# A change to a kernel

A Trainium2 kernel in raw Bass. Each change is traced through the code before it is run; then its result is given, and at the end why.

## The inputs

From the reference program:

~~~python
kernel_name = 'mk_flamingo_gated_d1_seqx_r8_45d129'
~~~

The reference program's inputs, by name, type and shape:

~~~text
x: float32 [2, 256, 256]
ctx_512: float32 [2, 512, 64]
g_xattn: float32 [1]
g_ffn: float32 [1]
L0_xattn_Wq: float32 [2048, 256]
L0_xattn_w_kc_q: float32 [16, 128, 192]
L0_xattn_w_kc_kv: float32 [16, 128, 64]
L0_xattn_W_qr: float32 [16, 192, 64]
L0_xattn_W_kr: float32 [16, 64, 64]
L0_xattn_Wo: float32 [256, 2048]
L0_ffn_gate_w: float32 [64, 256]
L0_ffn_gu_w: float32 [64, 128, 256]
L0_ffn_dp_w: float32 [64, 256, 64]
L0_ffn_sh_gate_w: float32 [64, 256]
L0_ffn_sh_up_w: float32 [64, 256]
L0_ffn_sh_down_w: float32 [256, 64]
L0_ffn_sh_gate1_w: float32 [1, 256]
~~~

## The kernel

This version passes the check below.

~~~python
from contextlib import ExitStack
import concourse.bass as bass
from concourse import mybir
from concourse.alu_op_type import AluOpType as ALU
F32 = mybir.dt.float32
F32R = mybir.dt.float32r
ACT = mybir.ActivationFunctionType
AX = mybir.AxisListType.X
P = 128
B, S, DIM = 2, 256, 256
L, DC = 512, 64
H, HK, CQ, R = 16, 128, 192, 64
E, EI, TOPK = 64, 64, 8
LN_EPS = 1e-5
TOK = B * S
NT = TOK // P
NC = DIM // P
NS = S // P
NL = L // P
HP = H // 2
QH = CQ // 2
TILES = B * 2 * NS
EP = E // 2
NP = EP + 1
W1COLS = 2 * 2 * (R + HK)
W2COLS = DC + 2 * DIM
W3COLS = 2 * (DC + DIM)
GU = NC * 2 * P
FW = GU + DIM
RING = 4
CI, CC, CS, CZ = 0, P, P + NL * DC, P + 2 * NL * DC
CONSTS = CZ + E
def gated_cross_attention_moe(nc, x, ctx, consts, gains, w_fold_r, w_fold_a, w_fold_b, gate_w, shared_gate1, w_experts, out):
    with ExitStack() as stack:
        def sb(name, shape, dt=F32):
            return stack.enter_context(nc.sbuf_tensor(name, shape, dt))
        def sem(name):
            return stack.enter_context(nc.semaphore(name))
        bank = [stack.enter_context(nc.psum_tensor(f"bank{i}", [P, 512], F32)) for i in range(8)]
        x_sb = sb("x_sb", [P, NT, DIM])
        ctx_sb = sb("ctx_sb", [P, B, NL, DC])
        con = sb("con", [P, CONSTS])
        gain_raw = sb("gain_raw", [P, 2])
        gain = sb("gain", [P, 2])
        eps = sb("eps", [P, 1])
        gate_raw = sb("gate_raw", [P, NC, E])
        gate_hl = sb("gate_hl", [P, NC, 2, E], F32R)
        g1_raw = sb("g1_raw", [P, NC, P])
        g1_hi = sb("g1_hi", [P, NC, P], F32R)
        g1_lo = sb("g1_lo", [P, NC, P], F32R)
        stats = sb("stats", [P, NT, 6])
        meanvar = sb("meanvar", [P, NT, 2])
        stdev = sb("stdev", [P, NT])
        rstd = sb("rstd", [P, NT])
        normed = sb("normed", [P, NT, DIM])
        nT_hi = sb("nT_hi", [P, NC, TOK], F32R)
        nT_lo = sb("nT_lo", [P, NC, TOK], F32R)
        kv = sb("kv", [P, B * NL, 2, DC])
        rot = sb("rot", [P, B * NL, DC])
        K_hi = sb("K_hi", [P, B, L], F32R)
        K_lo = sb("K_lo", [P, B, L], F32R)
        raw_r = sb("raw_r", [QH, W1COLS])
        raw_a = sb("raw_a", [P, W2COLS])
        raw_b = sb("raw_b", [P, W3COLS])
        rT = sb("rT", [P, HK])
        foldF = sb("foldF", [P, 2, DC])
        A_hi = sb("A_hi", [P, NC, P], F32R)
        A_lo = sb("A_lo", [P, NC, P], F32R)
        Bout = sb("Bout", [P, HP, DIM])
        Q = [sb(f"Q{h}", [P, TOK], F32R) for h in range(2)]
        nmax = sb("nmax", [P, TILES])
        rsum = sb("rsum", [P, TILES])
        rinv = sb("rinv", [P, TILES])
        prob = [sb(f"prob{i}", [P, L]) for i in range(4)]
        probT = [[sb(f"probT{b}{h}", [P, NL, S]) for h in range(2)] for b in range(B)]
        ctxT = sb("ctxT", [P, HP, TOK])
        x1 = sb("x1", [P, NT, DIM])
        logit = sb("logit", [P, NT, E])
        top8 = sb("top8", [P, NT, TOPK])
        cut = sb("cut", [P, NT, E])
        shifted = sb("shifted", [P, NT, E])
        chosen = sb("chosen", [P, NT, E])
        expl = sb("expl", [P, NT, E])
        picked = sb("picked", [P, NT, E])
        psumw = sb("psumw", [P, NT])
        pinv = sb("pinv", [P, NT])
        route = sb("route", [P, NT, E])
        routeT = sb("routeT", [P, TOK], F32R)
        ffn_raw = [sb(f"ffn_raw{i}", [P, FW]) for i in range(RING)]
        ffn_hi = [sb(f"ffn_hi{i}", [P, FW], F32R) for i in range(RING)]
        ffn_lo = [sb(f"ffn_lo{i}", [P, FW], F32R) for i in range(RING)]
        pick = [sb(f"pick{i}", [P, P], F32R) for i in range(RING)]
        act_g = [sb(f"act_g{i}", [P, TOK]) for i in range(2)]
        shared_g = sb("shared_g", [P, TOK])
        gu = [sb(f"gu{i}", [P, TOK]) for i in range(2)]
        weighted = [sb(f"weighted{i}", [P, TOK]) for i in range(2)]
        in_hi = [sb(f"in_hi{i}", [P, TOK], F32R) for i in range(2)]
        in_lo = [sb(f"in_lo{i}", [P, TOK], F32R) for i in range(2)]
        outT = sb("outT", [P, NC, TOK])
        fin = sb("fin", [P, NT, DIM])
        ident = con[:, CI:CI + P]
        cos = con[:, CC:CC + NL * DC].rearrange("p (l d) -> p l d", l=NL)
        sin = con[:, CS:CS + NL * DC].rearrange("p (l d) -> p l d", l=NL)
        stacked = con[:, CZ:CZ + E]
        names = """x_loaded ctx_loaded con_loaded raw_r_loaded raw_a_loaded raw_b_loaded small_loaded out_stored
            eps_set stat1 mv1 sd1 rstd1 norm1 xT1 xhi1 xlo1
            rope_cos rope_sin rope_done kT_made k_hi k_lo
            rT_made rT_copied F_made F_copied A_made A_hi_made A_lo_made B_made B_copied
            q_made q_hi q_lo scored max_made exp_made inv_made normalised transposed probT_copied
            attended ctx_copied gain_made gain_done
            out_made x1_made stat2 mv2 sd2 rstd2 norm2 xT2 xhi2 xlo2
            gate_hi gate_lo g1_split g1_rest logits_made logits_copied top_made cut_made shift_made chosen_made expl_made
            picked_made sum_made pinv_made route_made routeT_made routeT_hi routeT_lo
            w_hi w_lo pick_made gate_mm up_mm weight_mm silu_made shared_g_made gu_made weighted_made in_hi_made
            in_ready down_mm outT_copied outT_t fin_made""".split()
        s = {n: sem(n) for n in names}
        ffn_loaded = [sem(f"ffn_loaded{i}") for i in range(RING)]
        block = stack.enter_context(nc.Block())
        wr_r = w_fold_r.rearrange("t p n -> p t n")
        wa_r = w_fold_a.rearrange("t p n -> p t n")
        wb_r = w_fold_b.rearrange("t p n -> p t n")
        wf_r = w_experts.rearrange("t p n -> p t n")
        def tile_of(i):
            return i // NS % B, i // (B * NS), i % NS
        def dyn(ap3, t):
            return ap3[:, bass.ds(t, 1), :].rearrange("p a n -> p (a n)")
        @block.sync
        def _(sp):
            def load_r(t):
                sp.dma_start(raw_r[:, :], dyn(wr_r, t)).then_inc(s["raw_r_loaded"], 16)
            def load_a(t):
                sp.dma_start(raw_a[:, :], dyn(wa_r, t)).then_inc(s["raw_a_loaded"], 16)
            def load_b(t):
                sp.dma_start(raw_b[:, :], dyn(wb_r, t)).then_inc(s["raw_b_loaded"], 16)
            sp.dma_start(x_sb[:, :, :], x).then_inc(s["x_loaded"], 16)
            load_r(0)
            load_a(0)
            sp.dma_start(con[:, :], consts).then_inc(s["con_loaded"], 16)
            sp.dma_start(ctx_sb[:, :, :, :], ctx).then_inc(s["ctx_loaded"], 16)
            load_b(0)
            sp.dma_start(gain_raw[:, :], gains).then_inc(s["small_loaded"], 16)
            sp.dma_start(gate_raw[:, :, :], gate_w).then_inc(s["small_loaded"], 16)
            sp.dma_start(g1_raw[:, :, :], shared_gate1).then_inc(s["small_loaded"], 16)
            for q in range(RING):
                sp.dma_start(ffn_raw[q][:, :], dyn(wf_r, q)).then_inc(ffn_loaded[q], 16)
            with sp.Fori(1, HP) as t:
                sp.wait_ge(s["rT_made"], t)
                load_r(t)
                sp.wait_ge(s["A_made"], t)
                load_a(t)
                sp.wait_ge(s["B_made"], t)
                load_b(t)
            with sp.Fori(0, (NP - 1 - RING) // RING) as u:
                for j in range(RING):
                    sp.wait_ge(s["w_lo"], u * RING + j + 1)
                    sp.dma_start(ffn_raw[j][:, :], dyn(wf_r, u * RING + j + RING)).then_inc(ffn_loaded[j], 16)
            for q in range(NP - 1 - (NP - 1) % RING, NP):
                sp.wait_ge(s["w_lo"], q - RING + 1)
                sp.dma_start(ffn_raw[q % RING][:, :], wf_r[:, q, :]).then_inc(ffn_loaded[q % RING], 16)
            for tt in range(NT):
                sp.wait_ge(s["fin_made"], tt + 1)
                sp.dma_start(out[:, tt, :], fin[:, tt, :]).then_inc(s["out_stored"], 16)
            sp.wait_ge(s["out_stored"], 16 * NT)
        @block.gpsimd
        def _(pool):
            def split_lo(slot, q):
                pool.wait_ge(s["w_hi"], q + 1)
                nc.gpsimd.tensor_tensor(ffn_lo[slot][:, :], ffn_raw[slot][:, :], ffn_hi[slot][:, :].bitcast(F32),
                                        ALU.subtract).then_inc(s["w_lo"], 1)
            pool.wait_ge(s["small_loaded"], 48)
            pool.wait_ge(s["gate_hi"], 1)
            nc.gpsimd.tensor_tensor(gate_hl[:, :, 1, :], gate_raw[:, :, :], gate_hl[:, :, 0, :].bitcast(F32),
                                    ALU.subtract).then_inc(s["gate_lo"], 1)
            pool.wait_ge(s["g1_split"], 1)
            nc.gpsimd.tensor_tensor(g1_lo[:, :, :], g1_raw[:, :, :], g1_hi[:, :, :].bitcast(F32),
                                    ALU.subtract).then_inc(s["g1_rest"], 1)
            for q in range(2):
                split_lo(q, q)
            with pool.Fori(0, (NP - 1) // RING - 1) as u:
                for j in range(RING):
                    split_lo((2 + j) % RING, u * RING + j + 2)
            for q in range(NP - 1 - RING + 2, NP):
                split_lo(q % RING, q)
        @block.scalar
        def _(act):
            def copy(dst, src, done):
                nc.scalar.activation(dst, src, ACT.Copy).then_inc(s[done], 1)
            act.wait_ge(s["mv1"], NT)
            nc.scalar.activation(stdev[:, :], meanvar[:, :, 1], ACT.Sqrt, bias=eps[:, 0:1]).then_inc(s["sd1"], 1)
            act.preload_act_table(ACT.Exp)
            def fold_hi(t):
                act.wait_ge(s["A_made"], t + 1)
                copy(A_hi[:, :, :], bank[6][:, 0:NC * P].rearrange("p (c n) -> p c n", c=NC), "A_hi_made")
            def split_nT_hi(tt, b, made, done):
                act.wait_ge(s[made], tt + 1)
                copy(nT_hi[:, :, tt * P:(tt + 1) * P], bank[b][:, 0:NC * P].rearrange("p (c n) -> p c n", c=NC), done)
            for b in range(B):
                act.wait_ge(s["kT_made"], b + 1)
                copy(K_hi[:, b, :], bank[b][:, :], "k_hi")
            for tt in range(NT):
                split_nT_hi(tt, 2 + tt % 2, "xT1", "xhi1")
            fold_hi(0)
            def q_hi(t, h):
                act.wait_ge(s["q_made"], t + 1)
                copy(Q[h][0:DC, :], bank[5][DC * h:DC * h + DC, :], "q_hi")
            for h in range(2):
                q_hi(0, h)
            act.wait_ge(s["small_loaded"], 48)
            copy(gate_hl[:, :, 0, :], gate_raw[:, :, :], "gate_hi")
            copy(g1_hi[:, :, :], g1_raw[:, :, :], "g1_split")
            nc.scalar.activation(gain[:, :], gain_raw[:, :], ACT.Tanh).then_inc(s["gain_done"], 1)
            def exponentials(t, i):
                act.wait_ge(s["max_made"], t * TILES + i + 1)
                nc.scalar.activation(prob[i % 4][:, :], bank[i % 2][:, :], ACT.Exp, bias=nmax[:, i:i + 1],
                                     accum_out=rsum[:, i:i + 1]).then_inc(s["exp_made"], 1)
            def copy_probT(t, i):
                b, h, sc = tile_of(i)
                act.wait_ge(s["transposed"], t * TILES + i + 1)
                copy(probT[b][h][:, :, sc * P:(sc + 1) * P], bank[2 + i % 2][:, :].rearrange("p (l n) -> p l n", l=NL),
                     "probT_copied")
            def copy_ctx(t, b):
                act.wait_ge(s["attended"], t * B + b + 1)
                copy(dyn(ctxT[:, :, b * S:(b + 1) * S], t), bank[4][:, 0:S], "ctx_copied")
            def pair(t, first, last):
                for i in range(TILES):
                    if i == 6 and not last:
                        q_hi(t + 1, 0)
                    exponentials(t, i)
                    if i >= 2:
                        copy_probT(t, i - 2)
                    elif not first:
                        copy_probT(t - 1, TILES + i - 2)
                    if not first and i == 0:
                        q_hi(t, 1)
                    if not first and i in (1, 4):
                        copy_ctx(t - 1, i // 4)
                    if not last:
                        if i == 2:
                            fold_hi(t + 1)
            pair(0, True, False)
            with act.Fori(1, HP - 1) as t:
                pair(t, False, False)
            pair(HP - 1, False, True)
            copy_probT(HP - 1, TILES - 2)
            copy_ctx(HP - 1, 0)
            copy_probT(HP - 1, TILES - 1)
            copy_ctx(HP - 1, 1)
            def weights_hi(slot, q):
                act.wait_ge(ffn_loaded[slot], (q // RING) * 16 + 16)
                copy(ffn_hi[slot][:, :], ffn_raw[slot][:, :], "w_hi")
            weights_hi(0, 0)
            weights_hi(1, 1)
            for tt in range(NT):
                act.wait_ge(s["mv2"], tt + 1)
                nc.scalar.activation(stdev[:, tt:tt + 1], meanvar[:, tt, 1:2], ACT.Sqrt,
                                     bias=eps[:, 0:1]).then_inc(s["sd2"], 1)
                if tt:
                    split_nT_hi(tt - 1, 4 + (tt - 1) % 2, "xT2", "xhi2")
            act.preload_act_table(ACT.Exp)
            split_nT_hi(NT - 1, 4 + (NT - 1) % 2, "xT2", "xhi2")
            act.wait_ge(s["shift_made"], 1)
            nc.scalar.activation(expl[:, :, :], shifted[:, :, :], ACT.Exp).then_inc(s["expl_made"], 1)
            act.wait_ge(s["weight_mm"], 1)
            nc.scalar.activation(shared_g[:, :], bank[4][:, :], ACT.Sigmoid).then_inc(s["shared_g_made"], 1)
            act.preload_act_table(ACT.Silu)
            def silu(j, q, first=False):
                act.wait_ge(s["gate_mm"], q + 1)
                if not first:
                    act.wait_ge(s["gu_made"], q - 1)
                nc.scalar.activation(act_g[j % 2][:, :], bank[j % 2][:, :], ACT.Silu).then_inc(s["silu_made"], 1)
            def make_pick(slot, q):
                src = stacked[:, bass.ds((q - 1) * 2, 2)]
                nc.scalar.activation(pick[slot][:, :].rearrange("p (e n) -> p e n", e=2),
                                     src.unsqueeze(2).to_broadcast([P, 2, EI]), ACT.Copy).then_inc(s["pick_made"], 1)
            def ffn_pair(j, q):
                silu(j, q)
            silu(0, 0, first=True)
            act.wait_ge(s["routeT_made"], 1)
            copy(routeT[0:E, :], bank[3][0:E, :], "routeT_hi")
            make_pick(1, 1)
            make_pick(2, 2)
            weights_hi(2, 2)
            def step(j, q, ahead=True):
                silu(j, q)
                if ahead:
                    act.wait_ge(s["down_mm"], q - 1)
                    slot = (j + 2) % RING
                    act.wait_ge(ffn_loaded[slot], ((j + 2) // RING) * 16 + (q - j) * (16 // RING) + 16)
                    copy(ffn_hi[slot][:, :], ffn_raw[slot][:, :], "w_hi")
                    make_pick(slot, q + 2)
            silu(1, 1, first=True)
            act.wait_ge(ffn_loaded[3], 16)
            copy(ffn_hi[3][:, :], ffn_raw[3][:, :], "w_hi")
            make_pick(3, 3)
            for j in range(2, RING):
                step(j, j)
            step(RING, RING)
            with act.Fori(1, (NP - 1) // RING - 1) as u:
                for j in range(1, RING + 1):
                    step(j, u * RING + j)
            for q in range(NP - RING, NP):
                step((q - 1) % RING + 1 if False else q, q, ahead=q + 2 < NP)
            for c in range(NC):
                act.wait_ge(s["down_mm"], NP)
                if c == 0:
                    copy(outT[:, c, :], bank[6 + c][:, :], "outT_copied")
        @block.vector
        def _(dve):
            v = nc.vector
            def hold(name, n):
                dve.wait_ge(s[name], n)
            v.memset(eps[:, :], LN_EPS).then_inc(s["eps_set"], 1)
            hold("x_loaded", 16)
            for tt in range(NT):
                v.bn_stats(stats[:, tt, :], x_sb[:, tt, :]).then_inc(s["stat1"], 1)
            for tt in range(NT):
                hold("stat1", tt + 1)
                v.bn_aggr(meanvar[:, tt, :], stats[:, tt, :]).then_inc(s["mv1"], 1)
            hold("sd1", 1)
            v.reciprocal(rstd[:, :], stdev[:, :]).then_inc(s["rstd1"], 1)
            hold("rstd1", 1)
            for tt in range(NT):
                v.tensor_scalar(normed[:, tt, :], x_sb[:, tt, :], meanvar[:, tt, 0:1], rstd[:, tt:tt + 1],
                                ALU.subtract, ALU.mult).then_inc(s["norm1"], 1)
            hold("con_loaded", 16)
            hold("ctx_loaded", 16)
            half = DC // 2
            for b in range(B):
                rows = slice(b * NL, (b + 1) * NL)
                v.tensor_tensor(rot[:, rows, 0:half], ctx_sb[:, b, :, half:DC], sin[:, :, 0:half],
                                ALU.mult).then_inc(s["rope_sin"], 1)
                v.tensor_tensor(rot[:, rows, half:DC], ctx_sb[:, b, :, 0:half], sin[:, :, half:DC],
                                ALU.mult).then_inc(s["rope_sin"], 1)
                v.tensor_tensor(kv[:, rows, 0, :], ctx_sb[:, b, :, :], cos, ALU.mult).then_inc(s["rope_cos"], 1)
            for b in range(B):
                rows = slice(b * NL, (b + 1) * NL)
                hold("rope_sin", 2 * b + 2)
                hold("rope_cos", b + 1)
                v.tensor_tensor(kv[:, rows, 1, :], kv[:, rows, 0, :], rot[:, rows, :], ALU.add)
                v.tensor_tensor(kv[:, rows, 0, :], kv[:, rows, 0, :], rot[:, rows, :],
                                ALU.add).then_inc(s["rope_done"], 1)
            def copy_rT(t):
                hold("rT_made", t + 1)
                v.tensor_copy(rT[:, :], bank[6][:, 0:HK]).then_inc(s["rT_copied"], 1)
            def copy_F(t):
                hold("F_made", t + 1)
                v.tensor_copy(foldF[:, 0, :], bank[6][:, 0:DC]).then_inc(s["F_copied"], 1)
                v.tensor_copy(foldF[:, 1, :], bank[7][:, 0:DC]).then_inc(s["F_copied"], 1)
            def copy_B(t):
                hold("B_made", t + 1)
                v.tensor_copy(dyn(Bout, t), bank[7][:, 0:DIM]).then_inc(s["B_copied"], 1)
            def fold_lo(t):
                hold("A_hi_made", t + 1)
                v.tensor_tensor(A_lo[:, :, :], bank[6][:, 0:NC * P].rearrange("p (c n) -> p c n", c=NC),
                                A_hi[:, :, :].bitcast(F32), ALU.subtract).then_inc(s["A_lo_made"], 1)
            def q_lo(t, h):
                hold("q_hi", 2 * t + h + 1)
                v.tensor_tensor(Q[h][DC:P, :], bank[5][DC * h:DC * h + DC, :], Q[h][0:DC, :].bitcast(F32),
                                ALU.subtract).then_inc(s["q_lo"], 1)
            def split_nT_lo(tt, b, hi, done):
                hold(hi, tt + 1)
                v.tensor_tensor(nT_lo[:, :, tt * P:(tt + 1) * P],
                                bank[b][:, 0:NC * P].rearrange("p (c n) -> p c n", c=NC),
                                nT_hi[:, :, tt * P:(tt + 1) * P].bitcast(F32), ALU.subtract).then_inc(s[done], 1)
            copy_rT(0)
            copy_F(0)
            for b in range(B):
                hold("k_hi", b + 1)
                v.tensor_tensor(K_lo[:, b, :], bank[b][:, :], K_hi[:, b, :].bitcast(F32),
                                ALU.subtract).then_inc(s["k_lo"], 1)
            for tt in range(NT):
                split_nT_lo(tt, 2 + tt % 2, "xhi1", "xlo1")
            fold_lo(0)
            for h in range(2):
                q_lo(0, h)
            copy_B(0)
            def row_max(t, i):
                hold("scored", t * TILES + i + 1)
                v.tensor_reduce(nmax[:, i:i + 1], bank[i % 2][:, :], AX, ALU.max, negate=True).then_inc(s["max_made"], 1)
            def invert(t, i):
                hold("exp_made", t * TILES + i + 1)
                v.reciprocal(rinv[:, i:i + 1], rsum[:, i:i + 1]).then_inc(s["inv_made"], 1)
            def normalise(t, i):
                hold("inv_made", t * TILES + i + 1)
                v.tensor_scalar(prob[i % 4][:, :], prob[i % 4][:, :], rinv[:, i:i + 1], None,
                                ALU.mult).then_inc(s["normalised"], 1)
            def pair(t, first, last):
                for i in range(TILES):
                    row_max(t, i)
                    if i:
                        normalise(t, i - 1)
                    elif not first:
                        normalise(t - 1, TILES - 1)
                        q_lo(t, 1)
                    if not last:
                        if i == 0:
                            copy_rT(t + 1)
                        if i == 1:
                            copy_F(t + 1)
                        if i == 3:
                            fold_lo(t + 1)
                        if i == 6:
                            q_lo(t + 1, 0)
                        if i == 7:
                            copy_B(t + 1)
                    invert(t, i)
            pair(0, True, False)
            with dve.Fori(1, HP - 1) as t:
                pair(t, False, False)
            pair(HP - 1, False, True)
            normalise(HP - 1, TILES - 1)
            hold("gain_done", 1)
            for tt in range(NT):
                hold("out_made", tt + 1)
                v.scalar_tensor_tensor(out=x1[:, tt, :], in0=bank[tt % 2][:, 0:DIM], scalar=gain[:, 0:1],
                                       in1=x_sb[:, tt, :], op0=ALU.mult, op1=ALU.add).then_inc(s["x1_made"], 1)
                hold("x1_made", tt + 1)
                v.bn_stats(stats[:, tt, :], x1[:, tt, :]).then_inc(s["stat2"], 1)
                hold("stat2", tt + 1)
                v.bn_aggr(meanvar[:, tt, :], stats[:, tt, :]).then_inc(s["mv2"], 1)
                hold("sd2", tt + 1)
                v.reciprocal(rstd[:, tt:tt + 1], stdev[:, tt:tt + 1]).then_inc(s["rstd2"], 1)
                hold("rstd2", tt + 1)
                v.tensor_scalar(normed[:, tt, :], x1[:, tt, :], meanvar[:, tt, 0:1], rstd[:, tt:tt + 1],
                                ALU.subtract, ALU.mult).then_inc(s["norm2"], 1)
                if tt:
                    split_nT_lo(tt - 1, 4 + (tt - 1) % 2, "xhi2", "xlo2")
            split_nT_lo(NT - 1, 4 + (NT - 1) % 2, "xhi2", "xlo2")
            hold("logits_made", 1)
            v.tensor_copy(logit[:, :, :], bank[2][:, 0:NT * E].rearrange("p (t e) -> p t e", t=NT))\
                .then_inc(s["logits_copied"], 1)
            hold("logits_copied", 1)
            for tt in range(NT):
                v.max(top8[:, tt, :], logit[:, tt, :]).then_inc(s["top_made"], 1)
            hold("top_made", NT)
            v.tensor_tensor(shifted[:, :, :], logit[:, :, :], top8[:, :, 0:1].to_broadcast([P, NT, E]),
                            ALU.subtract).then_inc(s["shift_made"], 1)
            for tt in range(NT):
                v.match_replace(cut[:, tt, :], top8[:, tt, :], logit[:, tt, :], -3.0e38).then_inc(s["cut_made"], 1)
            hold("cut_made", NT)
            v.tensor_tensor(chosen[:, :, :], cut[:, :, :], logit[:, :, :], ALU.not_equal).then_inc(s["chosen_made"], 1)
            hold("chosen_made", 1)
            hold("expl_made", 1)
            v.tensor_tensor(picked[:, :, :], expl[:, :, :], chosen[:, :, :], ALU.mult).then_inc(s["picked_made"], 1)
            hold("picked_made", 1)
            v.tensor_reduce(psumw[:, :], picked[:, :, :], AX, ALU.add).then_inc(s["sum_made"], 1)
            hold("sum_made", 1)
            v.reciprocal(pinv[:, :], psumw[:, :]).then_inc(s["pinv_made"], 1)
            hold("pinv_made", 1)
            v.tensor_tensor(route[:, :, :], picked[:, :, :], pinv[:, :].unsqueeze(2).to_broadcast([P, NT, E]),
                            ALU.mult).then_inc(s["route_made"], 1)
            def inner(j, q, first=False, weight=None):
                hold("silu_made", q + 1)
                hold("up_mm", q + 1)
                v.tensor_tensor(gu[j % 2][:, :], act_g[j % 2][:, :], bank[2 + j % 2][:, :],
                                ALU.mult).then_inc(s["gu_made"], 1)
                if weight is None:
                    hold("weight_mm", q + 1)
                hold("gu_made", q + 1)
                v.tensor_tensor(weighted[j % 2][:, :], gu[j % 2][:, :],
                                bank[4 + j % 2][:, :] if weight is None else weight, ALU.mult)\
                    .then_inc(s["weighted_made"], 1)
                if not first:
                    hold("down_mm", q - 1)
                hold("weighted_made", q + 1)
                v.tensor_copy(in_hi[j % 2][:, :], weighted[j % 2][:, :]).then_inc(s["in_hi_made"], 1)
                hold("in_hi_made", q + 1)
                v.tensor_tensor(in_lo[j % 2][:, :], weighted[j % 2][:, :], in_hi[j % 2][:, :].bitcast(F32),
                                ALU.subtract).then_inc(s["in_ready"], 1)
            hold("shared_g_made", 1)
            inner(0, 0, first=True, weight=shared_g[:, :])
            hold("routeT_hi", 1)
            v.tensor_tensor(routeT[E:2 * E, :], bank[3][0:E, :], routeT[0:E, :].bitcast(F32),
                            ALU.subtract).then_inc(s["routeT_lo"], 1)
            inner(1, 1, first=True)
            for q in range(2, RING + 1):
                inner(q, q)
            with dve.Fori(1, (NP - 1) // RING) as u:
                for j in range(1, RING + 1):
                    inner(j, u * RING + j)
            hold("down_mm", NP)
            v.tensor_copy(outT[:, 1, :], bank[7][:, :]).then_inc(s["outT_copied"], 1)
            for tt in range(NT):
                hold("outT_t", tt + 1)
                v.scalar_tensor_tensor(out=fin[:, tt, :], in0=bank[tt][:, 0:DIM], scalar=gain[:, 1:2],
                                       in1=x1[:, tt, :], op0=ALU.mult, op1=ALU.add).then_inc(s["fin_made"], 1)
        @block.tensor
        def _(pe):
            mm = nc.tensor.matmul
            def hold(name, n):
                pe.wait_ge(s[name], n)
            def fold_r(t):
                hold("raw_r_loaded", t * 16 + 16)
                for c in range(2):
                    for h in range(2):
                        at = (2 * h + c) * (R + HK)
                        last = mm(bank[6][R * h:R * h + R, 0:HK], raw_r[:, at:at + R], raw_r[:, at + R:at + R + HK],
                                  start=(c == 0), stop=(c == 1))
                last.then_inc(s["rT_made"], 1)
            def fold_f(t, b_free=None):
                hold("rT_copied", t + 1)
                hold("raw_a_loaded", t * 16 + 16)
                if b_free is not None:
                    hold("B_copied", b_free)
                for h in range(2):
                    last = mm(bank[6 + h][:, 0:DC], rT[R * h:R * h + R, :], raw_a[R * h:R * h + R, 0:DC],
                              start=True, stop=True)
                last.then_inc(s["F_made"], 1)
            def fold_a(t):
                hold("F_copied", 2 * t + 2)
                for h in range(2):
                    for c in range(NC):
                        at = DC + h * DIM + c * P
                        last = mm(bank[6][:, c * P + h * DC:c * P + (h + 1) * DC], raw_a[:, at:at + P],
                                  foldF[:, h, :], start=True, stop=True)
                last.then_inc(s["A_made"], 1)
            def fold_b(t):
                hold("raw_b_loaded", t * 16 + 16)
                for h in range(2):
                    at = h * (DC + DIM)
                    last = mm(bank[7][DC * h:DC * h + DC, 0:DIM], raw_b[:, at:at + DC],
                              raw_b[:, at + DC:at + DC + DIM], start=True, stop=True)
                last.then_inc(s["B_made"], 1)
            parts = [(A_hi, nT_hi, c) for c in range(NC)] + [(A_hi, nT_lo, c) for c in range(NC)] \
                + [(A_lo, nT_hi, c) for c in range(NC)]
            def queries(t, which):
                if which == 0:
                    hold("A_hi_made", t + 1)
                    hold("A_lo_made", t + 1)
                for n in range(3 * which, 3 * which + 3):
                    w, y, c = parts[n]
                    last = mm(bank[5][:, :], w[:, c, :], y[:, c, :], start=(n == 0), stop=(n == 5))
                if which:
                    last.then_inc(s["q_made"], 1)
            fold_r(0)
            fold_f(0)
            hold("con_loaded", 16)
            for b in range(B):
                hold("rope_done", b + 1)
                for c in range(NL):
                    last = nc.tensor.transpose(bank[b][:, c * P:(c + 1) * P],
                                               kv[:, b * NL + c, :, :].rearrange("p a d -> p (a d)"), ident)
                last.then_inc(s["kT_made"], 1)
            def transpose_normed(tt, b, norm, done):
                hold(norm, tt + 1)
                for c in range(NC):
                    last = nc.tensor.transpose(bank[b][:, c * P:(c + 1) * P], normed[:, tt, c * P:(c + 1) * P], ident)
                last.then_inc(s[done], 1)
            for tt in range(NT):
                if tt >= 2:
                    hold("xlo1", tt - 1)
                transpose_normed(tt, 2 + tt % 2, "norm1", "xT1")
            fold_a(0)
            hold("xlo1", NT)
            queries(0, 0)
            queries(0, 1)
            fold_b(0)
            hold("k_lo", B)
            def scores(t, i):
                b, h, sc = tile_of(i)
                if i % (B * NS) == 0:
                    hold("q_lo", 2 * t + h + 1)
                rows = slice(b * S + sc * P, b * S + (sc + 1) * P)
                mm(bank[i % 2][:, :], Q[h][:, rows], K_hi[:, b, :], start=True, stop=False)
                mm(bank[i % 2][:, :], Q[h][:, rows], K_lo[:, b, :], start=False, stop=True).then_inc(s["scored"], 1)
            def transposes(t, i, free=True):
                if free:
                    hold("probT_copied", t * TILES + i - 1)
                hold("normalised", t * TILES + i + 1)
                for c in range(NL):
                    last = nc.tensor.transpose(bank[2 + i % 2][:, c * P:(c + 1) * P], prob[i % 4][:, c * P:(c + 1) * P],
                                               ident)
                last.then_inc(s["transposed"], 1)
            def attend(t, b):
                if b:
                    hold("ctx_copied", t * B + 1)
                hold("probT_copied", t * TILES + B * NS + (b + 1) * NS)
                for c in range(NL):
                    for h in range(2):
                        last = mm(bank[4][DC * h:DC * h + DC, 0:S], kv[:, b * NL + c, 0, :], probT[b][h][:, c, :],
                                  start=(c == 0), stop=(c == NL - 1))
                last.then_inc(s["attended"], 1)
            def pair(t, first, last):
                for i in range(TILES):
                    if not first or i >= 2:
                        hold("exp_made", t * TILES + i - 1)
                    scores(t, i)
                    if i >= 2:
                        transposes(t, i - 2, free=not first or i >= 4)
                    elif not first:
                        transposes(t - 1, TILES + i - 2)
                    if not first:
                        if i == 0:
                            attend(t - 1, 0)
                        if i == 3:
                            attend(t - 1, 1)
                        if i == 6:
                            hold("ctx_copied", t * B)
                    if not last:
                        if i == 0:
                            fold_r(t + 1)
                        if i == 1:
                            fold_f(t + 1, t + 1)
                        if i == 2:
                            fold_a(t + 1)
                        if i == 4:
                            queries(t + 1, 0)
                        if i == 5:
                            queries(t + 1, 1)
                        if i == 6:
                            fold_b(t + 1)
            pair(0, True, False)
            with pe.Fori(1, HP - 1) as t:
                pair(t, False, False)
            pair(HP - 1, False, True)
            transposes(HP - 1, TILES - 2)
            attend(HP - 1, 0)
            transposes(HP - 1, TILES - 1)
            hold("B_copied", HP)
            for tt in range(NT):
                if tt == 1:
                    attend(HP - 1, 1)
                hold("ctx_copied", (HP - 1) * B + tt // NS + 1)
                if tt >= 2:
                    hold("x1_made", tt - 1)
                for p in range(HP):
                    last = mm(bank[tt % 2][:, 0:DIM], ctxT[:, p, tt * P:(tt + 1) * P], Bout[:, p, :],
                              start=(p == 0), stop=(p == HP - 1))
                last.then_inc(s["out_made"], 1)
                if tt:
                    if tt >= 3:
                        hold("xlo2", tt - 2)
                    transpose_normed(tt - 1, 4 + (tt - 1) % 2, "norm2", "xT2")
            hold("xlo2", NT - 2)
            transpose_normed(NT - 1, 4 + (NT - 1) % 2, "norm2", "xT2")
            hold("xlo2", NT)
            hold("gate_lo", 1)
            for tt in range(NT):
                rows = slice(tt * P, (tt + 1) * P)
                n = 0
                for c in range(NC):
                    for y, g in ((nT_hi, 0), (nT_hi, 1), (nT_lo, 0)):
                        last = mm(bank[2][:, tt * E:(tt + 1) * E], y[:, c, rows], gate_hl[:, c, g, :],
                                  start=(n == 0), stop=(n == 3 * NC - 1))
                        n += 1
            last.then_inc(s["logits_made"], 1)
            def three_parts(dst, hi, lo, done):
                n = 0
                for c in range(NC):
                    for w, y in ((hi(c), nT_hi), (hi(c), nT_lo), (lo(c), nT_hi)):
                        last = mm(dst, w, y[:, c, :], start=(n == 0), stop=(n == 3 * NC - 1))
                        n += 1
                last.then_inc(s[done], 1)
            def gate_up(j, q, free=True):
                slot = j % RING
                hold("w_lo", q + 1)
                for k, (b, done, used) in enumerate(((j % 2, "gate_mm", "silu_made"), (2 + j % 2, "up_mm", "gu_made"))):
                    if free:
                        hold(used, q - 1)
                    three_parts(bank[b][:, :],
                                lambda c: ffn_hi[slot][:, (2 * c + k) * P:(2 * c + k + 1) * P],
                                lambda c: ffn_lo[slot][:, (2 * c + k) * P:(2 * c + k + 1) * P], done)
            def weight(j, q, free=True):
                hold("pick_made", q)
                if free:
                    hold("weighted_made", q - 1)
                mm(bank[4 + j % 2][:, :], pick[j % RING][:, :], routeT[:, :], start=True,
                   stop=True).then_inc(s["weight_mm"], 1)
            def down(j, q, first=False, last_pair=False):
                hold("in_ready", q + 1)
                slot = j % RING
                for c in range(NC):
                    rows = slice(GU + c * P, GU + (c + 1) * P)
                    for n, (w, y) in enumerate(((ffn_hi, in_hi), (ffn_hi, in_lo), (ffn_lo, in_hi))):
                        last = mm(bank[6 + c][:, :], w[slot][:, rows], y[j % 2][:, :], start=(first and n == 0),
                                  stop=(last_pair and n == 2), skip_group_check=True)
                last.then_inc(s["down_mm"], 1)
            hold("logits_copied", 1)
            hold("g1_rest", 1)
            three_parts(bank[4][:, :], lambda c: g1_hi[:, c, :], lambda c: g1_lo[:, c, :], "weight_mm")
            gate_up(0, 0, free=False)
            for tt in range(NT):
                hold("route_made", 1)
                last = nc.tensor.transpose(bank[3][0:E, tt * P:(tt + 1) * P], route[:, tt, :], ident)
            last.then_inc(s["routeT_made"], 1)
            hold("routeT_lo", 1)
            gate_up(1, 1, free=False)
            weight(1, 1, free=False)
            down(0, 0, first=True)
            for q in range(2, RING + 1):
                gate_up(q, q)
                weight(q, q)
                down(q - 1, q - 1)
            with pe.Fori(1, (NP - 1) // RING) as u:
                for j in range(1, RING + 1):
                    gate_up(j, u * RING + j)
                    weight(j, u * RING + j)
                    down(j - 1, u * RING + j - 1)
            down(NP - 1, NP - 1, last_pair=True)
            hold("outT_copied", 2)
            hold("in_ready", NP)
            for tt in range(NT):
                for c in range(NC):
                    last = nc.tensor.transpose(bank[tt][:, c * P:(c + 1) * P], outT[:, c, tt * P:(tt + 1) * P], ident)
                last.then_inc(s["outT_t"], 1)
def kernel(x, ctx_512, g_xattn, g_ffn, L0_xattn_Wq, L0_xattn_w_kc_q, L0_xattn_w_kc_kv, L0_xattn_W_qr, L0_xattn_W_kr,
           L0_xattn_Wo, L0_ffn_gate_w, L0_ffn_gu_w, L0_ffn_dp_w, L0_ffn_sh_gate_w, L0_ffn_sh_up_w, L0_ffn_sh_down_w,
           L0_ffn_sh_gate1_w):
    import numpy as np
    import concourse.bacc as bacc
    from concourse.bass_utils import run_bass_kernel_spmd
    (x, ctx_512, g_xattn, g_ffn, Wq, kcq, kckv, Wqr, Wkr, Wo, gate, gu, dp, shg, shu, shd, shg1) = [
        np.asarray(a) for a in (x, ctx_512, g_xattn, g_ffn, L0_xattn_Wq, L0_xattn_w_kc_q, L0_xattn_w_kc_kv,
                                L0_xattn_W_qr, L0_xattn_W_kr, L0_xattn_Wo, L0_ffn_gate_w, L0_ffn_gu_w, L0_ffn_dp_w,
                                L0_ffn_sh_gate_w, L0_ffn_sh_up_w, L0_ffn_sh_down_w, L0_ffn_sh_gate1_w)]
    f32 = np.float32
    freq = f32(1.0) / f32(10000.0) ** (np.arange(0, DC, 2, dtype=f32) / f32(DC))
    angle = np.arange(L, dtype=f32)[:, None] * freq[None, :]
    cos = np.repeat(np.cos(angle), 2, axis=-1)
    sin = np.repeat(np.sin(angle), 2, axis=-1)
    sin = np.concatenate([-sin[:, :DC // 2], sin[:, DC // 2:]], axis=-1)
    rows = lambda a: a.reshape(NL, P, DC).transpose(1, 0, 2).reshape(P, NL * DC)
    consts = np.concatenate([np.eye(P, dtype=f32), rows(cos), rows(sin),
                             np.concatenate([np.eye(E, dtype=f32)] * 2)], axis=1).astype(f32)
    x_in = x.reshape(NT, P, DIM).transpose(1, 0, 2)
    ctx_in = ctx_512.reshape(B, NL, P, DC).transpose(2, 0, 1, 3)
    gains = np.broadcast_to(np.concatenate([g_xattn, g_ffn])[None, :], (P, 2))
    fq = np.concatenate([Wqr, kcq.transpose(0, 2, 1)], axis=2)
    fq = fq.reshape(HP, 2, 2, QH, R + HK).transpose(0, 3, 1, 2, 4).reshape(HP, QH, W1COLS)
    by_pair = lambda a: a.reshape(HP, 2, HK, -1).transpose(0, 2, 1, 3).reshape(HP, HK, -1)
    fa = np.concatenate([Wkr.transpose(0, 2, 1).reshape(HP, P, DC), by_pair(Wq.reshape(H, HK, DIM))], axis=2)
    fb = by_pair(np.concatenate([kckv, Wo.T.reshape(H, HK, DIM)], axis=2))
    by_chunk = lambda a: a.T.reshape(NC, P, -1).transpose(1, 0, 2)
    gate_in = by_chunk(gate)
    g1_in = np.broadcast_to(by_chunk(shg1), (P, NC, P))
    gu_sh = np.zeros((2, 2, EI, DIM), f32)
    gu_sh[0, 0], gu_sh[1, 0] = shg, shu
    gu_all = gu.reshape(EP, 2, 2, EI, DIM).transpose(0, 2, 1, 3, 4)
    gu_all = np.concatenate([gu_sh[None], gu_all]).reshape(NP, 2, P, NC, P).transpose(0, 4, 3, 1, 2)
    dp_sh = np.zeros((2, EI, DIM), f32)
    dp_sh[0] = shd.T
    dp_all = np.concatenate([dp_sh[None], dp.transpose(0, 2, 1).reshape(EP, 2, EI, DIM)]).reshape(NP, P, DIM)
    experts = np.concatenate([gu_all.reshape(NP, P, GU), dp_all], axis=2)
    arrays = {"x": x_in, "ctx": ctx_in, "consts": consts, "gains": gains, "w_fold_r": fq, "w_fold_a": fa, "w_fold_b": fb,
              "gate_w": gate_in, "shared_gate1": g1_in, "w_experts": experts}
    nc = bacc.Bacc("TRN2", target_bir_lowering=False, num_devices=1)
    ins, args = {}, []
    for name, a in arrays.items():
        a = np.ascontiguousarray(a)
        ins[f"in_{name}"] = a
        args.append(nc.dram_tensor(f"in_{name}", a.shape, mybir.dt.from_np(a.dtype), kind="ExternalInput").ap())
    out = nc.dram_tensor("result", (TOK, DIM), F32, kind="ExternalOutput").ap()
    gated_cross_attention_moe(nc, *args, out.rearrange("(t p) c -> p t c", p=P))
    r = run_bass_kernel_spmd(nc, [ins], core_ids=[0])
    return r.results[0]["result"].reshape(B, S, DIM)
~~~

## The check

Each version is built for the chip and then run in the instruction-level simulator with its race detector on. The run must end, and the outputs must be finite and agree with the reference within bounds. A version can fail by a data race, a semaphore race, a deadlock, NaN or inf, wrong values, a read of memory that it has not written, or a refusal by the build. The simulator fills memory that was never written with NaN and refuses most reads of bytes that still belong to an earlier tile.

## Change 1, to the kernel above

~~~diff
--- before.py
+++ after.py
@@ -121,7 +121,7 @@
         wb_r = w_fold_b.rearrange("t p n -> p t n")
         wf_r = w_experts.rearrange("t p n -> p t n")
         def tile_of(i):
-            return i // NS % B, i // (B * NS), i % NS
+            return i // (2 * NS), i // NS % 2, i % NS
         def dyn(ap3, t):
             return ap3[:, bass.ds(t, 1), :].rearrange("p a n -> p (a n)")
         @block.sync
@@ -223,6 +223,8 @@
                 copy(dyn(ctxT[:, :, b * S:(b + 1) * S], t), bank[4][:, 0:S], "ctx_copied")
             def pair(t, first, last):
                 for i in range(TILES):
+                    if i == 0 and not first:
+                        q_hi(t, 1)
                     if i == 6 and not last:
                         q_hi(t + 1, 0)
                     exponentials(t, i)
@@ -230,20 +232,18 @@
                         copy_probT(t, i - 2)
                     elif not first:
                         copy_probT(t - 1, TILES + i - 2)
-                    if not first and i == 0:
-                        q_hi(t, 1)
-                    if not first and i in (1, 4):
+                    if not first and i in (1, 5):
                         copy_ctx(t - 1, i // 4)
                     if not last:
-                        if i == 2:
+                        if i == 3:
                             fold_hi(t + 1)
             pair(0, True, False)
             with act.Fori(1, HP - 1) as t:
                 pair(t, False, False)
             pair(HP - 1, False, True)
             copy_probT(HP - 1, TILES - 2)
+            copy_probT(HP - 1, TILES - 1)
             copy_ctx(HP - 1, 0)
-            copy_probT(HP - 1, TILES - 1)
             copy_ctx(HP - 1, 1)
             def weights_hi(slot, q):
                 act.wait_ge(ffn_loaded[slot], (q // RING) * 16 + 16)
@@ -348,7 +348,7 @@
                 v.tensor_copy(foldF[:, 1, :], bank[7][:, 0:DC]).then_inc(s["F_copied"], 1)
             def copy_B(t):
                 hold("B_made", t + 1)
-                v.tensor_copy(dyn(Bout, t), bank[7][:, 0:DIM]).then_inc(s["B_copied"], 1)
+                v.tensor_copy(dyn(Bout, t), bank[7][:, DIM:2 * DIM]).then_inc(s["B_copied"], 1)
             def fold_lo(t):
                 hold("A_hi_made", t + 1)
                 v.tensor_tensor(A_lo[:, :, :], bank[6][:, 0:NC * P].rearrange("p (c n) -> p c n", c=NC),
@@ -397,12 +397,12 @@
                             copy_rT(t + 1)
                         if i == 1:
                             copy_F(t + 1)
+                        if i == 2:
+                            copy_B(t + 1)
                         if i == 3:
                             fold_lo(t + 1)
                         if i == 6:
                             q_lo(t + 1, 0)
-                        if i == 7:
-                            copy_B(t + 1)
                     invert(t, i)
             pair(0, True, False)
             with dve.Fori(1, HP - 1) as t:
@@ -497,11 +497,9 @@
                         last = mm(bank[6][R * h:R * h + R, 0:HK], raw_r[:, at:at + R], raw_r[:, at + R:at + R + HK],
                                   start=(c == 0), stop=(c == 1))
                 last.then_inc(s["rT_made"], 1)
-            def fold_f(t, b_free=None):
+            def fold_f(t):
                 hold("rT_copied", t + 1)
                 hold("raw_a_loaded", t * 16 + 16)
-                if b_free is not None:
-                    hold("B_copied", b_free)
                 for h in range(2):
                     last = mm(bank[6 + h][:, 0:DC], rT[R * h:R * h + R, :], raw_a[R * h:R * h + R, 0:DC],
                               start=True, stop=True)
@@ -514,11 +512,13 @@
                         last = mm(bank[6][:, c * P + h * DC:c * P + (h + 1) * DC], raw_a[:, at:at + P],
                                   foldF[:, h, :], start=True, stop=True)
                 last.then_inc(s["A_made"], 1)
-            def fold_b(t):
+            def fold_b(t, last_copied=True):
                 hold("raw_b_loaded", t * 16 + 16)
+                if last_copied:
+                    hold("B_copied", t)
                 for h in range(2):
                     at = h * (DC + DIM)
-                    last = mm(bank[7][DC * h:DC * h + DC, 0:DIM], raw_b[:, at:at + DC],
+                    last = mm(bank[7][DC * h:DC * h + DC, DIM:2 * DIM], raw_b[:, at:at + DC],
                               raw_b[:, at + DC:at + DC + DIM], start=True, stop=True)
                 last.then_inc(s["B_made"], 1)
             parts = [(A_hi, nT_hi, c) for c in range(NC)] + [(A_hi, nT_lo, c) for c in range(NC)] \
@@ -554,11 +554,11 @@
             hold("xlo1", NT)
             queries(0, 0)
             queries(0, 1)
-            fold_b(0)
+            fold_b(0, last_copied=False)
             hold("k_lo", B)
             def scores(t, i):
                 b, h, sc = tile_of(i)
-                if i % (B * NS) == 0:
+                if b == 0 and sc == 0:
                     hold("q_lo", 2 * t + h + 1)
                 rows = slice(b * S + sc * P, b * S + (sc + 1) * P)
                 mm(bank[i % 2][:, :], Q[h][:, rows], K_hi[:, b, :], start=True, stop=False)
@@ -571,55 +571,52 @@
                     last = nc.tensor.transpose(bank[2 + i % 2][:, c * P:(c + 1) * P], prob[i % 4][:, c * P:(c + 1) * P],
                                                ident)
                 last.then_inc(s["transposed"], 1)
-            def attend(t, b):
-                if b:
-                    hold("ctx_copied", t * B + 1)
-                hold("probT_copied", t * TILES + B * NS + (b + 1) * NS)
-                for c in range(NL):
+            def attend(t, b, chunks, free=True):
+                if chunks[0] == 0:
+                    hold("probT_copied", t * TILES + (b + 1) * 2 * NS)
+                    if free:
+                        hold("ctx_copied", t * B + b)
+                for c in chunks:
                     for h in range(2):
                         last = mm(bank[4][DC * h:DC * h + DC, 0:S], kv[:, b * NL + c, 0, :], probT[b][h][:, c, :],
                                   start=(c == 0), stop=(c == NL - 1))
-                last.then_inc(s["attended"], 1)
+                if chunks[-1] == NL - 1:
+                    last.then_inc(s["attended"], 1)
+            first_half, second_half = range(NL // 2), range(NL // 2, NL)
             def pair(t, first, last):
                 for i in range(TILES):
                     if not first or i >= 2:
                         hold("exp_made", t * TILES + i - 1)
                     scores(t, i)
+                    if not last and i == 0:
+                        fold_r(t + 1)
                     if i >= 2:
                         transposes(t, i - 2, free=not first or i >= 4)
                     elif not first:
                         transposes(t - 1, TILES + i - 2)
-                    if not first:
-                        if i == 0:
-                            attend(t - 1, 0)
-                        if i == 3:
-                            attend(t - 1, 1)
-                        if i == 6:
-                            hold("ctx_copied", t * B)
                     if not last:
-                        if i == 0:
-                            fold_r(t + 1)
                         if i == 1:
-                            fold_f(t + 1, t + 1)
+                            fold_b(t + 1)
+                            fold_f(t + 1)
                         if i == 2:
                             fold_a(t + 1)
-                        if i == 4:
+                        if i == 5:
                             queries(t + 1, 0)
-                        if i == 5:
                             queries(t + 1, 1)
-                        if i == 6:
-                            fold_b(t + 1)
+                    if not first and i in (3, 4):
+                        attend(t - 1, 1, (first_half, second_half)[i - 3])
+                    if i >= 6:
+                        attend(t, 0, (first_half, second_half)[i - 6], free=not first)
             pair(0, True, False)
             with pe.Fori(1, HP - 1) as t:
                 pair(t, False, False)
             pair(HP - 1, False, True)
             transposes(HP - 1, TILES - 2)
-            attend(HP - 1, 0)
             transposes(HP - 1, TILES - 1)
             hold("B_copied", HP)
             for tt in range(NT):
                 if tt == 1:
-                    attend(HP - 1, 1)
+                    attend(HP - 1, 1, range(NL))
                 hold("ctx_copied", (HP - 1) * B + tt // NS + 1)
                 if tt >= 2:
                     hold("x1_made", tt - 1)
@@ -683,8 +680,8 @@
                 hold("route_made", 1)
                 last = nc.tensor.transpose(bank[3][0:E, tt * P:(tt + 1) * P], route[:, tt, :], ident)
             last.then_inc(s["routeT_made"], 1)
+            gate_up(1, 1, free=False)
             hold("routeT_lo", 1)
-            gate_up(1, 1, free=False)
             weight(1, 1, free=False)
             down(0, 0, first=True)
             for q in range(2, RING + 1):
~~~

### Trace

1. Hunks in order.
- `tile_of`: tile i is now (b, h, sc) = (i//4, i//2%2, i%2). It touches Q, K, probT and bank 0/1 use.
- ACT `pair`: `q_hi(t, 1)` moves ahead of `exponentials(t, 0)`; `copy_ctx(t-1, 1)` moves from i=4 to i=5; `fold_hi(t+1)` from i=2 to i=3.
- ACT tail: `copy_probT(HP-1, 7)` now precedes both `copy_ctx`.
- DVE `copy_B`: reads bank 7 columns 256:512, moved from i=7 to i=2.
- PE `fold_f`: loses its `B_copied` wait. `fold_b` gains `hold("B_copied", t)`, writes bank 7 columns 256:512, and moves to i=1 before `fold_f`.
- PE `scores`: the q_lo wait sits at b==0, sc==0.
- PE `attend`: split into chunks; b=0 runs at i=6,7 of its own pair, b=1 at i=3,4 of the next (bank 4, probT). `fold_r` and `queries` are re-placed. The old `hold("ctx_copied", t * B)` at i=6 goes.
- PE tail: `attend(HP-1, 0)` leaves; `attend(HP-1, 1, range(NL))` stays at tt==1.
- PE expert start: `gate_up(1, 1, free=False)` now precedes `hold("routeT_lo", 1)` (banks 1 and 3).

2. Q buffers. Q[0] serves tiles 0,1,4,5 and Q[1] serves 2,3,6,7. Can `q_hi(t+1, 0)` at ACT i=6 overwrite Q[0] under tile 5's scores? ACT has by then run `exponentials(t, 5)`, which waited `max_made` t*8+6, and that row_max waited `scored` t*8+6. The reads are over. For `q_hi(t, 1)` at i=0, `exponentials(t-1, 7)` gives the same proof for tile 7. Readers wait: tile 0 on q_lo 2t+1, tile 2 on q_lo 2t+2. Tiles 4 to 7 reuse the same contents.

3. Bank 5. `queries(t+1, 0)` starts it at PE i=5. Its last reader, `q_lo(t, 1)`, was awaited by `scores(t, 2)` through q_lo 2t+2, and `q_lo` itself waits for `q_hi`. The writes follow the reads. Both query halves now run together, after A_hi_made and A_lo_made t+2; fold_hi and fold_lo sit at i=3 on their engines, and neither needs anything from PE beyond i=3. There is no cycle.

4. Bank 7. With t=0: PE i=1 runs `fold_b(1)` after `B_copied` 1 (the prelude `copy_B(0)`), then `fold_f(1)` into columns 0:64. Could `copy_B(1)` read bank 7 while `fold_f(1)` writes it? DVE takes `copy_F(1)` at i=1 first, and that waits `F_made` 2; `copy_B(1)` comes at i=2. The PE writes are finished. The next PE writer is `fold_b(2)`, after `B_copied` 2, which DVE raises after its copy_F reads. The start flag of `fold_f` clears bits, not data, by the Trainium skill's PSUM page, and the `fold_b` groups are single matmuls already complete. `fold_b(0)` skips the wait, but `fold_a(0)` before it held `F_copied` 2, so bank 7 had been read.

5. Loads. `load_b(t+1)` waits rT_made, A_made and B_made t+1, all raised in pair t-1 (or the prelude for t=0), so `fold_b(t+1)` at i=1 gets its data. No SP wait depends on something behind that point.

6. Bank 6. `fold_r(t+1)` at i=0 follows `queries(t, 0)`, which held A_hi_made and A_lo_made t+1, so both readers of A are finished. `fold_f` waits `rT_copied` t+2.

7. Bank 4 and probT, middle trip t=3. `attend(3, 0)` at i=6 waits probT_copied 28 (tiles 0..3 of pair 3; ACT copies tile 3 at i=5) and ctx_copied 6. ACT's sixth ctx copy, `copy_ctx(2, 1)`, is at i=5 and waits attended 6, raised by `attend(2, 1)` second half at PE i=4. That one began at i=3 with probT_copied 24 and ctx_copied 5; ACT meets both at i=1. All producers precede their consumers. Overwriting probT[0] starts with `copy_probT(3, 0)` at ACT i=2, after `copy_ctx(2, 0)` at i=1 waited attended 5. Overwriting probT[1] starts at i=6, after attended 6 at i=5. First trip: `attend(0, 0, free=False)` finds bank 4 unused. The split group stays alone in bank 4, with bits set by c=0 and later chunks accumulating.

8. Attention tail, HP-1=7. `transposes(7, 6)` waits probT_copied 61 and `transposes(7, 7)` waits 62, both met by ACT i=6 and i=7. At tt=0 the wait is ctx_copied 15. At tt=1 `attend(7, 1, range(4))` waits 64 and 15; ACT issued both. Is `transpose_normed(0, 4, ...)` into bank 4 safe against `copy_ctx(7, 1)`? It holds norm2 1, which needs sd2 1, whose Sqrt is behind `copy_ctx(7, 1)` on ACT. The Trainium skill's PSUM page calls the ScalarE queue strict FIFO, so that copy is before it. This closes too.

9. Expert start. The route transposes write `bank[3][0:E, ...]` and raise `routeT_made`. Readers: ACT `copy(routeT[0:E, :], bank[3][0:E, :], "routeT_hi")`, after `routeT_made`; then DVE `tensor_tensor(routeT[E:2 * E, :], bank[3][0:E, :], ...)`, after `routeT_hi`, raising `routeT_lo`. Who waits for those before bank 3 is written again? `gate_up(1, 1, free=False)`: slot 1, `hold("w_lo", 2)`, then k=0 writes bank j%2 = 1 and k=1 writes bank 2+j%2 = 3. With free False the `hold(used, q - 1)` line is skipped. The lone wait is w_lo 2, raised by Pool's `split_lo(1, 1)`, which depends on w_hi 2 from `weights_hi(1, 1)`. That runs on ACT before the second normalisation, far ahead of `routeT_hi`.

10. Does anything else order it? `hold("routeT_lo", 1)` now stands after the whole `gate_up`. The waits before the transposes (`route_made`, `logits_copied`, `g1_rest`) precede the routeT copies. So `up_mm`'s matmuls, full 128 partitions by 512 columns, the first with start=True, write bank 3 with no ordering against the ACT read or the DVE read of partitions 0:64. Only six matmuls into bank 1 lie between. The DVE read additionally waits for the ACT copy and for `inner(0, 0)` ahead of it in DVE order, so the overwrite can well land before it. The skill's PSUM page says same bank and quadrant accesses by two engines are not arbitrated and raise `PSUM_COLLISION`. Routing weights in routeT could also become up-projection values.

11. Remaining order there: `weight(1, 1)` still waits `routeT_lo` and pick_made, and `silu(1, 1, first=True)` waits gate_mm 2. No added wait points backward, so PE does not hang.

12. Weighing: the attention re-ordering closes throughout. The unordered write of bank 3 against the routeT_hi and routeT_lo reads is present on every schedule, as no semaphore path exists. Wrong values would be its consequence, but the race detector should meet the conflict first. The forecast is a data race on bank 3.

Verdict before the run: it fails with a data race (chance of passing: 3 in 100).

### Result

The version failed with a data race.

~~~text
PsumBankConflict: PSUM bank conflict (core 0): Activation READ(bank3) and the earlier PE WRITE(bank3) both use PSUM bank 3, partitions 0-31, and nothing orders them: the earlier instruction is PE instruction #770 and engine Activation is only synchronized with PE instructions through #758.
Prior Instruction I-1600 :  PE Matmult out=[dt.float32@bank3_set:[[512, 128], [1, 512]]] in=[dt.float32r@nT_hi_set+512:[[1024, 128], [1, 512]], dt.float32r@ffn_lo1_set+384:[[768, 128], [1, 128]]] start_tensor_calc=False stop_tensor_calc=True tile_size=(128, 128) tile_position=(0, 0)  update:S[up_mm]++1
Current Instruction I-417 : ACT Activation wait:S[routeT_made]>=1 out=[dt.float32r@routeT_set:[[512, 64], [1, 512]]] in=[dt.float32@bank3_set:[[512, 64], [1, 512]], 0, 1, 0] func=ActivationFunctionType.Copy  update:S[routeT_hi]++1
~~~

## Trying a fix

Steps 9 and 10 found this: I-1600, the `up_mm` matmul reading `ffn_lo1` (PE #770), writes bank 3 while I-417, the `routeT_hi` copy, is synchronized with PE only through #758. `hold("routeT_lo", 1)` must precede `gate_up(1, 1, free=False)`, covering both readers.

~~~diff
--- before.py
+++ after.py
@@ -681,6 +681,6 @@
                 last = nc.tensor.transpose(bank[3][0:E, tt * P:(tt + 1) * P], route[:, tt, :], ident)
             last.then_inc(s["routeT_made"], 1)
+            hold("routeT_lo", 1)
             gate_up(1, 1, free=False)
-            hold("routeT_lo", 1)
             weight(1, 1, free=False)
             down(0, 0, first=True)
~~~

`routeT_lo` is raised by the DVE read of bank 3, which itself waited for `routeT_hi`, so one wait covers both readers. The risk is a deadlock: `inner(0, 0)` stands before that DVE read, but it needs only `gate_up(0, 0)` and `shared_g_made`, both supplied earlier. The attention re-ordering is kept whole and closes in the trace. A second fault hidden later is unlikely, because the expert loop is unchanged. Chance of passing: 95 in 100.

The patched version passed the check.

The run confirms that waiting for `routeT_lo` first removes the race; the patched version was not run on a chip. "Must precede `gate_up(1, 1, free=False)`" is too strong: the gate half writes bank 1, so the wait could stand between the halves, or the route transposes and both reads could use bank 5. The patch orders more than needed and gives up this overlap, keeping the attention re-ordering.

## Why change 1 failed

The deciding rule comes from the message and the Trainium skill's PSUM page: two engines' accesses to one bank and quadrant are not arbitrated, so the program must order them. Before the change, the wait ahead of the second expert block protected the transposed route. A chip could be harmed too (not run): a `PSUM_COLLISION`, or up-projection values read as routing weights.

The trace in hindsight. Steps 9 and 10 decided it, and both hold: `w_lo` 2 was the lone wait inside `gate_up(1, 1, free=False)`, and `routeT_lo` came too late for both readers. The message names the ACT read; the DVE read is the same fault and not separately reported.

The patched version's pass supports steps 2 to 8 in the simulator, since it keeps all of the attention re-ordering, though no run tested those hunks one by one. That PE #758 is the last route transpose is inferred, from the ACT wait on `routeT_made` and the count of twelve matmuls up to #770.

To carry over. When a PE block that fills a PSUM bank is moved above a wait, list which bank and quadrants each half writes. Check that every earlier read or write of those quadrants by another engine is still ordered before it, by a direct wait or through a chain of waits, especially where `free=False` drops the usual wait.
